# A change to a kernel

A Trainium2 kernel in Tile for eight cores. Each change is traced through the code before it is run; then its result is given, and at the end why.

## The inputs

From the reference program:

~~~python
kernel_name = 'mk_prb_d1_jaxref_r4_9bbe10'
~~~

The reference program's inputs, by name, type and shape, before any split over the cores:

~~~text
L0_attn_x: bfloat16 [2, 2048, 512]
L0_attn_Wq: bfloat16 [512, 512]
L0_attn_bq: bfloat16 [512]
L0_attn_Wk: bfloat16 [512, 64]
L0_attn_bk: bfloat16 [64]
L0_attn_Wv: bfloat16 [512, 64]
L0_attn_bv: bfloat16 [64]
L0_attn_Wo: bfloat16 [512, 512]
L0_attn_bo: bfloat16 [512]
L0_ffn_gate_w: bfloat16 [512, 8]
L0_ffn_w_gate: bfloat16 [8, 512, 352]
L0_ffn_w_up: bfloat16 [8, 512, 352]
L0_ffn_w_down: bfloat16 [8, 352, 512]
L0_ffn_sw_gate: bfloat16 [512, 704]
L0_ffn_sw_up: bfloat16 [512, 704]
L0_ffn_sw_down: bfloat16 [704, 512]
~~~

## The kernel

This version passes the check below. Parts that the changes do not touch are left out, as marked.

~~~python
import numpy as np
import ml_dtypes
import concourse.bass as bass
import concourse.tile as tile
from concourse import mybir
from concourse.libnrt import PhysicalAddress, get_dma_mask_from_physical, logical_to_physical_core_id
BF = mybir.dt.bfloat16
F32 = mybir.dt.float32
U32 = mybir.dt.uint32
ALU = mybir.AluOpType
ACTF = mybir.ActivationFunctionType
AX = mybir.AxisListType
GROUPS = [list(range(8))]
CAP = 96
NE = 8
D = 512
HT = [(0, 128), (128, 128), (256, 96)]
ST_T = [(0, 128), (128, 128), (256, 128), (384, 128), (512, 96), (608, 96)]
SHIFT = 60.0
SHIFT0 = 40.0
TORD = (3, 0, 1, 2)
NWARM = 26
# ... lines 23 to 28 stand in the diff
    bf = ml_dtypes.bfloat16
    ident = np.eye(128, dtype=np.float32)
    p = np.arange(128)
    ustrict = (p[:, None] < p[None, :]).astype(np.float32)
    ones = np.ones((128, 128), np.float32)
    tri = np.where(p[None, :] <= p[:, None], 0.0, NEG).astype(np.float32)
    bm = np.where((p[None, :] % 32) <= (p[:, None] % 32), NEG, 0.0).astype(np.float32)
    c = np.concatenate([ident, ustrict, ones, tri, bm], axis=1).astype(bf)
    a = np.zeros((4, 128, 128), np.float32)
    for j in range(4):
        for q in range(128):
            jj, ii = q // 32, q % 32
            r = ii if jj > j else ii - 1
            if r >= 0:
                a[j, r::32, q] = 1.0
    a = a.astype(bf)
# ... lines 45 to 58 stand in the diff
    with es:
        cp = es.enter_context(tc.sbuf_pool(name="consts", bufs=1))
        wk = es.enter_context(tc.sbuf_pool(name="work", bufs=2))
        dram = es.enter_context(tc.tile_pool(name="dram", bufs=1, space=bass.MemoryType.DRAM))
        one = es.enter_context(tc.sbuf_pool(name="one", bufs=1))
        ps = es.enter_context(tc.psum_pool(name="ps", bufs=2))
        psS = es.enter_context(tc.psum_pool(name="psS", bufs=5))
        psO = es.enter_context(tc.psum_pool(name="psO", bufs=1))
        def ct(shape, dt, name):
            return cp.tile(shape, dt, name=name)
        ordered = [False]
        def mmul(*a, **k):
            m = nc.tensor.matmul(*a, **k)
            if ordered[0]:
                tc.keep_in_program_order(m)
            return m
        def act(*a, **k):
            m = nc.scalar.activation(*a, **k)
            if ordered[0] and PINACT:
                tc.keep_in_program_order(m)
            return m
        def ptr(*a, **k):
            m = nc.tensor.transpose(*a, **k)
            if ordered[0]:
                tc.keep_in_program_order(m)
            return m
        pid_sp = nc.sync.partition_id()
        j_sp = nc.sync.snap(pid_sp % 4, min_val=0, max_val=3)
        warm = ct([128, 2], F32, "warm")
        nc.vector.memset(warm[:], 0.0)
        nc.scalar.activation(warm[:, 1:2], warm[:, 0:1], ACTF.Exp)
        pid_dve = nc.vector.partition_id()
        b4_dve = nc.vector.snap((pid_dve // 4) * 4, min_val=0, max_val=4)
        probe = ct([128, 16], F32, "probe")
        nc.vector.memset(probe[:], 0.0)
        nc.vector.tensor_copy(probe[:, 15:16], probe[:, bass.ds(b4_dve, 1)])
        xt = ct([128, 4, D], BF, "xt")
        xv = x[0].rearrange("(i j) d -> i j d", j=4)
        for t in TORD:
            nc.sync.dma_start(
                out=xt[:, t, :],
                in_=xv[128 * t : 128 * t + 128, bass.ds(j_sp, 1), :].rearrange("p o d -> p (o d)"),
# ... lines 101 to 103 left out
        ident, ustr, ones, tri, bmask = (cm[:, 128 * i : 128 * i + 128] for i in range(5))
# ... lines 105 to 112 left out
        wq = one.tile([128, 4, D], BF, name="wq", tag="wqQm")
        nc.sync.dma_start(out=wq[:], in_=ins["L0_attn_Wq"].rearrange("(k p) n -> p k n", p=128))
        gw = ct([128, 4, NE], BF, "gw")
        nc.sync.dma_start(out=gw[:], in_=ins["L0_ffn_gate_w"].rearrange("(k p) n -> p k n", p=128))
        base = ct([128, 16], F32, "base")
        nc.sync.dma_start(out=base[:], in_=base_d[:, :])
        amask = ct([128, 128], BF, "amask")
        lastl = nc.sync.dma_start(out=amask[:], in_=a_d[bass.ds(j_sp, 1), :, :].rearrange("o p n -> (o p) n"))
# ... lines 121 to 126 left out
        xn = ct([128, 4, D], BF, "xn")
        xnT = ct([128, 4, 512], BF, "xnT")
        xT = one.tile([128, 4, 512], BF, name="xT", tag="xTHs")
        pw = psO.tile([128, 512], F32, name="pw", tag="po")
        for i in range(NWARM):
            nc.tensor.matmul(pw[:, 128 * (i % 4) : 128 * (i % 4) + 128], ident, ident, start=True, stop=True)
        def transp1(s, dst, t, eng, keep=0):
            pt = ps.tile([128, 4, 128], BF, name="pt", tag="A")
            for k in range(4):
                nc.tensor.transpose(pt[:, k, :], s[:, t, 128 * k : 128 * k + 128], ident)
            for i in range(keep):
                tc.keep_in_program_order(
                    nc.tensor.matmul(pw[:, 128 * (i % 4) : 128 * (i % 4) + 128], ident, ident, start=True, stop=True))
            if eng is nc.scalar:
                nc.scalar.copy(dst[:, :, 128 * t : 128 * t + 128], pt[:])
            else:
                eng.tensor_copy(dst[:, :, 128 * t : 128 * t + 128], pt[:])
        pqf = {}
        def project_q(lo, n):
            nb_ = max(1, n // 128)
            qe = wk.tile([128, 4, n], BF, name=f"Qe{lo}", tag="P", bufs=3)
            if n == 128:
# ... lines 149 to 153 left out
                for g in range(4):
                    nc.scalar.activation(qe[:, g, :], pq[:, g, :], ACTF.Identity, bias=bq[:, g : g + 1])
            else:
                for g in range(4):
# ... lines 158 to 161 left out
                    nc.scalar.activation(qe[:, g, :], pq[:], ACTF.Identity, bias=bq[:, g : g + 1])
            return qe
        Q4 = ct([128, 16, 512], BF, "Q4")
        Q4v = Q4[:].rearrange("p (g h) q -> p g h q", h=4)
        for t in TORD:
# ... lines 167 to 170 left out
            nc.vector.tensor_scalar(xn[:, t, :], xt[:, t, :], mv[:, t, 0:1], rstd[:, t : t + 1],
                                    ALU.subtract, ALU.mult)
            transp1(xn, xnT, t, nc.scalar, 4)
# ... lines 174 to 177 left out
        nc.vector.tensor_scalar(kvown[:], pkv[:], bkv[:, 0:1], None, ALU.add)
        KVall = ct([128, 8, 512], BF, "KVall")
        coll = []
        with tc.collective(replica_groups=GROUPS, shared_outs=[KVall[:]], sems=1) as cc:
            (recv,) = cc.sems
            cc.remote_dma_broadcast_einops(KVall[:], kvown[:], remote_sem=recv, repeat="R p f -> S p R f")
            cc.wait_inc(recv, 16, acquire=[KVall[:]])
        Qe3 = project_q(384, 128)
        for hh in range(4):
            for r in range(4):
                if r == 3:
                    nc.scalar.copy(Q4v[32 * r : 32 * r + 32, :, hh, 384:512], Qe3[32 * hh : 32 * hh + 32, :, :])
                else:
                    nc.vector.tensor_copy(Q4v[32 * r : 32 * r + 32, :, hh, 384:512], Qe3[32 * hh : 32 * hh + 32, :, :])
        for t in range(4):
            transp1(xt, xT, t, nc.scalar)
        pcs = ps.tile([128, NE], F32, name="pcs", tag="A")
        for k in range(4):
            nc.tensor.matmul(pcs[:], ones, gw[:, k, :], start=k == 0, stop=k == 3)
        cs = ct([128, NE], F32, "cs")
        nc.scalar.copy(cs[:], pcs[:])
        plg = ps.tile([128, 4, NE], F32, name="plg", tag="A")
# ... lines 200 to 208 left out
        with tc.issue_after(lastw.ins):
            for hh in range(4):
                for r in range(4):
                    lastw2 = nc.sync.dma_start(out=Q4v[32 * r : 32 * r + 32, :, hh, 0:384],
                                               in_=Qe[32 * hh : 32 * hh + 32, :, :])
        swd = ct([128, 6, D], BF, "swd")
        wo = ct([128, 4, D], BF, "wo")
        bo = ct([128, D], BF, "bo")
        wg = ct([128, NE, 4, 352], BF, "wg")
        wu = ct([128, NE, 4, 352], BF, "wu")
        wd = ct([128, NE, 3, D], BF, "wd")
        with tc.issue_after(lastw2.ins):
            nc.sync.dma_start(out=swd[:, 0:4, :], in_=ins["L0_ffn_sw_down"][0:512, :].rearrange("(k p) n -> p k n", p=128))
            nc.sync.dma_start(out=swd[0:96, 4:6, :], in_=ins["L0_ffn_sw_down"][512:704, :].rearrange("(k p) n -> p k n", p=96))
            nc.sync.dma_start(out=bo[:], in_=ins["L0_attn_bo"].rearrange("(o n) -> o n", o=1).to_broadcast([128, D]))
            for e in range(NE):
                nc.sync.dma_start(out=wg[:, e, :, :], in_=ins["L0_ffn_w_gate"][e].rearrange("(k p) n -> p k n", p=128))
                nc.sync.dma_start(out=wu[:, e, :, :], in_=ins["L0_ffn_w_up"][e].rearrange("(k p) n -> p k n", p=128))
                nc.sync.dma_start(out=wd[:, e, 0:2, :], in_=ins["L0_ffn_w_down"][e, 0:256, :].rearrange("(k p) n -> p k n", p=128))
                nc.sync.dma_start(out=wd[0:96, e, 2, :], in_=ins["L0_ffn_w_down"][e, 256:352, :])
                if e == 0:
                    nc.sync.dma_start(out=wo[:], in_=ins["L0_attn_Wo"].rearrange("(k p) n -> p k n", p=128))
        KVb = one.tile([128, 16, 128], BF, name="KVb", tag="KVbOT")
        nc.vector.tensor_copy(
            KVb[:].rearrange("p kb (j i) -> p kb j i", j=4),
            KVall[:, bass.ds(b4_dve, 4), :].rearrange("p j (kb i) -> p kb j i", kb=16))
        KS = [ct([128, 4, 128], BF, f"KS{kv}") for kv in range(2)]
        KVr = KVb[:].rearrange("p (n r) k -> p n r k", r=4)
# ... lines 237 to 243 stand in the diff
        for b in range(2):
            for r in range(1, 4):
                nc.gpsimd.memset(Pd[b][:, r, :, 0 : 32 * r], 0.0)
        Xs = [dram.tile([NE * CAP, D], BF, name=f"Xs{h}") for h in range(2)]
        Ys = [dram.tile([NE * CAP, D], BF, name=f"Ys{h}") for h in range(2)]
        zero = one.tile([128, D], BF, name="zero", tag="sm")
        nc.vector.tensor_scalar(zero[:], KVb[:].rearrange("p a b -> p (a b)")[:, 0:512], 0.0, None, ALU.mult)
        for h in (1, 0):
            nc.gpsimd.dma_start(
# ... lines 253 to 265 stand in the diff
            posb = ct([128, 4, NE], F32, "posb")
            nc.vector.tensor_tensor(posb[:], pos[:], base[:, 0:8].unsqueeze(1).to_broadcast([128, 4, NE]), ALU.add)
            for kk in range(2):
                nc.vector.tensor_tensor(tmpo[:, kk, :, :], oh[:, kk, :, :], pos[:], ALU.mult)
            nc.vector.tensor_reduce(inw[:], tmpo[:], AX.X, ALU.add)
# ... lines 271 to 277 stand in the diff
            s0 = ct([128, 2, 4], F32, "s0")
            nc.vector.tensor_scalar(s0[:], inw[:], -100000.0, 100000.0, ALU.mult, ALU.add)
            nc.vector.tensor_tensor(s0[:], s0[:], slots[:], ALU.add)
            nc.vector.tensor_copy(sidx[:], s0[:])
            nc.vector.tensor_tensor(wts[:], wts[:], inw[:], ALU.mult)
            for h in (1, 0):
                scs = []
                for t in (2 * h + 1, 2 * h):
                    for kk in range(2):
                        sc = nc.gpsimd.indirect_dma_start(
                            out=Xs[h][:, :], out_offset=bass.IndirectOffsetOnAxis(ap=sidx[:, kk, t : t + 1], axis=0),
                            in_=xn[:, t, :], in_offset=None, bounds_check=NE * CAP - 1, oob_is_err=False)
                        for prev in scs:
                            tc.declare_no_dep(sc.ins, prev.ins, reason="distinct rows")
                        scs.append(sc)
        Qm = one.tile([128, 16, 128], BF, name="Qm", tag="wqQm")
        mneg = ct([128, 16], BF, "mneg")
        mT = ct([16, 128], BF, "mT")
        def first_tile_max():
            for g in range(4):
                kv = g // 2
                pm = ps.tile([128, 4, 128], F32, name="pm", tag="A")
                for hh in range(4):
                    mmul(pm[:, hh, :], Q4[32 * kv : 32 * kv + 32, 4 * g + hh, 0:128],
                                     kvown[32 * kv : 32 * kv + 32, 0:128], start=True, stop=True)
                sm = one.tile([128, 4, 128], F32, name="sm")
                nc.vector.tensor_tensor(sm[:], pm[:], tri.unsqueeze(1).to_broadcast([128, 4, 128]), ALU.add)
                nc.vector.tensor_reduce(mneg[:, 4 * g : 4 * g + 4], sm[:], AX.X, ALU.max, negate=True)
                yield 0.5
            pmt = ps.tile([16, 128], BF, name="pmt", tag="A")
            ptr(pmt[:], mneg[:], ident)
            nc.vector.tensor_copy(mT[:], pmt[:])
            for r in range(4):
                nc.gpsimd.dma_start(out=Qm[32 * r : 32 * r + 1, :, :], in_=mT[:])
            yield 0.2
        acc = ct([128, 4, D], F32, "acc")
        for t in range(4):
            nc.gpsimd.tensor_tensor(acc[:, t, :], xt[:, t, :], bo[:], ALU.add)
        def glu(dst, pg, n, hs):
            gu = wk.tile([128, 2, n], F32, name=f"gu{n}", tag="gu")
            nc.vector.tensor_copy(gu[:hs], pg)
            th = wk.tile([128, 256], F32, name="th")
            act(th[:hs, :n], gu[:hs, 0, :], ACTF.Tanh, scale=0.5)
            a = wk.tile([128, 256], F32, name="a")
            nc.vector.scalar_tensor_tensor(a[:hs, :n], th[:hs, :n], 1.0, gu[:hs, 0, :], ALU.add, ALU.mult)
            nc.vector.scalar_tensor_tensor(dst, a[:hs, :n], 0.5, gu[:hs, 1, :], ALU.mult, ALU.mult)
        Hs = one.tile([128, 6, 512], BF, name="Hs", tag="xTHs")
        def shared_stream():
            for i, (h0, hs) in enumerate(ST_T):
                for half in range(2):
                    pg = ps.tile([128, 2, 256], F32, name="pg", tag="A")
                    for gu, w in enumerate((swg, swu)):
                        for k in range(4):
                            mmul(pg[:hs, gu, :], w[:, k, h0 : h0 + hs], xnT[:, k, 256 * half : 256 * half + 256],
                                             start=k == 0, stop=k == 3)
                        if gu == 0:
                            yield 0.52
                    glu(Hs[:hs, i, 256 * half : 256 * half + 256], pg[:hs], 256, hs)
                    yield 0.53
            for t in range(4):
                pd = ps.tile([128, D], F32, name="pd", tag="A")
                for i, (h0, hs) in enumerate(ST_T):
                    mmul(pd[:], Hs[:hs, i, 128 * t : 128 * t + 128], swd[:hs, i, :], start=i == 0, stop=i == 5)
                    if i in (1, 3):
                        yield 0.53
                nc.vector.tensor_tensor(acc[:, t, :], acc[:, t, :], pd[:], ALU.add)
                yield 0.53
        def routed_stream(h):
            xgs, xgTs, Hes = {}, {}, {}
            def gather_in(p):
                xg = wk.tile([CAP, 2, D], BF, name="xg", tag="xg")
                nc.gpsimd.dma_start(out=xg[:], in_=Xs[h][2 * p * CAP : 2 * (p + 1) * CAP, :].rearrange("(a p) d -> p a d", p=CAP))
                xgs[p] = xg
            def turn(p):
                xg = xgs[p]
                pt = ps.tile([128, 2, 4, CAP], BF, name="ptx", tag="A")
                for a in range(2):
                    for k in range(4):
                        ptr(pt[:, a, k, :], xg[:, a, 128 * k : 128 * k + 128], ident[0:CAP, 0:CAP])
                xgT = wk.tile([128, 2, 4, CAP], BF, name="xgT")
                nc.vector.tensor_copy(xgT[:], pt[:])
                xgTs[2 * p], xgTs[2 * p + 1] = xgT[:, 0, :, :], xgT[:, 1, :, :]
            def up(e, tiles):
                if e not in Hes:
                    Hes[e] = wk.tile([128, 3, CAP], BF, name="He", bufs=3)
                i0, n = tiles[0], len(tiles)
                hs = HT[i0][1]
                pg = ps.tile([128, 2, n, CAP], F32, name="pgr", tag="A")
                for gu, w in enumerate((wg, wu)):
                    for i in tiles:
                        h0 = HT[i][0]
                        for k in range(4):
                            mmul(pg[:hs, gu, i - i0, :], w[:, e, k, h0 : h0 + hs], xgTs[e][:, k, :], start=k == 0, stop=k == 3)
                    if gu == 0 and n == 2:
                        yield 0.4
                glu(Hes[e][:hs, i0 : i0 + n, :].rearrange("p i q -> p (i q)"),
                    pg[:hs].rearrange("p g i q -> p g (i q)"), n * CAP, hs)
            def down(e):
                pd = ps.tile([CAP, D], F32, name="pdr", tag="A")
                for i, (h0, hs) in enumerate(HT):
                    mmul(pd[:], Hes[e][:hs, i, :], wd[:hs, e, i, :], start=i == 0, stop=i == 2)
                ye = wk.tile([CAP, D], BF, name="ye", tag="y")
                nc.vector.tensor_copy(ye[:], pd[:])
                nc.sync.dma_start(out=Ys[h][e * CAP : (e + 1) * CAP, :], in_=ye[:])
            gather_in(0)
            gather_in(1)
            turn(0)
            yield 0.45
            for e in range(NE):
                yield from up(e, (0, 1))
                yield 0.4
                if e % 2 == 0 and e + 2 < NE:
                    turn(e // 2 + 1)
                    if e + 4 < NE:
                        gather_in(e // 2 + 2)
                    yield 0.45
                yield from up(e, (2,))
                yield 0.4
                if e:
                    down(e - 1)
                    yield 0.8
# ... lines 399 to 416 stand in the diff
            tiles = [psS.tile([128, 512], F32, name="pS", tag="S") for _ in range(4)]
            def mm(o, l, rr, start, stop):
                mmul(o, l, rr, start=start, stop=stop, skip_group_check=diag)
            views = []
            for r in range(4):
                w = 128 - 32 * r if diag else 128
                views.append((tiles[r][:, 0 : 4 * w].rearrange("p (h q) -> p h q", h=4), w))
# ... lines 424 to 455 stand in the diff
                    mmul(po[:, hh, :], P[:, r, hh, :], Vs[:, 4 * n + r, kv, :],
# ... lines 457 to 466 stand in the diff
            while tails:
                t, g, ob = tails.pop(0)
# ... lines 469 to 486 stand in the diff
                    replica_groups=GROUPS, shared_outs=ev2, sems=2, alternate_barrier_sems=True)), ev2]
            cc = coll[0]
            ev = coll[1][t % 2]
            recv = cc.sems[t % 2]
            for arm in tc.SwitchCoreId([mybir.EngineType.Pool], n=256):
                rank = arm.logical % 8
                node = arm.node_id_4
                first = arm.logical - rank
# ... lines 495 to 501 stand in the diff
                        get_dma_mask_from_physical(logical_to_physical_core_id(first + r, node), dst_phys).bit_count()
                        for r in range(8))
                    cc.wait_inc(recv, total, acquire=[ev])
            views_out[t] = ev
        def emit_store(t):
            ev = views_out[t]
            for b in range(2):
                nc.sync.dma_start(
                    out=out[b].rearrange("(i j) d -> i j d", j=4)[128 * t : 128 * t + 128, :, :],
                    in_=ev[:, 4 * b : 4 * b + 4, :])
        def all_ffn():
            fm = first_tile_max()
            for i, c in enumerate(shared_stream()):
                yield c
                if 8 <= i <= 24 and i % 4 == 0:
                    yield next(fm)
            for h in (1, 0):
                yield from routed_stream(h)
                for tt in (2 * h + 1, 2 * h):
                    fetch(tt)
                    ready.append(tt)
        stack = es.enter_context(ExitStack())
        ready = []
        quads = [(t, g, n) for t in (3, 2, 1, 0) for g in range(4) for n in range(t + 1)]
        cost = [1.35 if n == t else 2.3 for t, g, n in quads]
        ffn = all_ffn()
        FTOT = 12 * 1.05 + 4 * 1.6 + 2.2 + 2 * (16 * 0.8 + 8 * 0.4 + 4 * 0.45)
        FEND = 0.96
        budget = 0.0
        done = 0.0
# ... lines 532 to 538 stand in the diff
            v2 = scores(*qq)
            Ps.append(pbuf(*qq))
            softexp(*qq, v2, Ps[-1], range(4))
        start_quad(quads[0])
        Vs = ct([128, 16, 2, 33], BF, "Vs")
        nc.gpsimd.memset(Vs[:, :, :, 32:33], 1.0)
        for hb in range(2):
            pv = psS.tile([128, 8, 128], BF, name="pv", tag="S")
            for k8 in range(8):
                nc.tensor.transpose(pv[:, k8, :], KVb[:, hb * 8 + k8, :], ident)
            nc.vector.tensor_copy(Vs[:, hb * 8 : hb * 8 + 8, :, 0:32],
                                  pv[:, :, 64:128].rearrange("p k (v d) -> p k v d", v=2))
        for _ in range(3):
            done += next(ffn)
        start_quad(quads[1])
        nmean = ct([128, 4], F32, "nmean")
        nmi = nc.vector.tensor_scalar(nmean[:], mv[:, :, 0], -1.0, None, ALU.mult)
        tc.keep_in_program_order(nmi)
        lg = ct([128, 4, NE], F32, "lg")
        top = ct([128, 4, 8], F32, "top")
        tix = ct([128, 4, 8], U32, "tix")
        pe_ = ct([128, 4, NE], F32, "pe_")
        nb = ct([128, 4], F32, "nb")
        ssum = ct([128, 4], F32, "ssum")
        for t in range(4):
            lgi = nc.vector.scalar_tensor_tensor(lg[:, t, :], cs[:], nmean[:, t : t + 1], plg[:, t, :], ALU.mult, ALU.add)
# ... lines 565 to 568 left out
        nc.vector.scalar_tensor_tensor(nb[:], top[:, :, 0], -1.0, rstd[:], ALU.mult, ALU.mult)
        for t in range(4):
            nc.scalar.activation(pe_[:, t, :], lg[:, t, :], ACTF.Exp, bias=nb[:, t : t + 1], scale=rstd[:, t : t + 1])
# ... lines 572 to 574 left out
        nc.vector.tensor_tensor(dl[:], dl[:], rstd[:], ALU.mult)
        nc.scalar.activation(p2[:], dl[:], ACTF.Exp)
        nc.vector.tensor_reduce(ssum[:], pe_[:], AX.X, ALU.add)
        wts = ct([128, 2, 4], F32, "wts")
        nc.vector.reciprocal(wts[:, 0, :], ssum[:])
        nc.vector.tensor_tensor(wts[:, 1, :], p2[:], wts[:, 0, :], ALU.mult)
        tif = ct([128, 2, 4], F32, "tif")
        nc.vector.tensor_copy(tif[:], tix[:, :, 0:2].rearrange("p t k -> p k t"))
        oh = ct([128, 2, 4, NE], F32, "oh")
        for kk in range(2):
            nc.vector.tensor_tensor(
                oh[:, kk, :, :], tif[:, kk, :].unsqueeze(2).to_broadcast([128, 4, NE]),
                base[:, 8:16].unsqueeze(1).to_broadcast([128, 4, NE]), ALU.is_equal)
        mm = ct([128, 4, NE], BF, "mm")
        mpre = ct([128, 4, NE], BF, "mpre")
        nc.vector.tensor_tensor(mm[:], oh[:, 0, :, :], oh[:, 1, :, :], ALU.add)
        for t in (0, 2):
            nc.vector.memset(mpre[:, t, :], 0.0)
            nc.vector.tensor_copy(mpre[:, t + 1, :], mm[:, t, :])
        gidx = ct([128, 2, 4], U32, "gidx")
# ... lines 595 to 600 stand in the diff
            while live and done < budget:
                c = next(ffn, None)
                if c is None:
                    live = False
                    break
                done += c
        for qi, (t, g, n) in enumerate(quads):
# ... lines 608 to 614 stand in the diff
                router_tail()
            if nxt:
                P2 = pbuf(*nxt)
                Ps.append(P2)
                softexp(*nxt, v2, P2, (0, 1))
            fill(0.5 * amount)
            if nxt:
                softexp(*nxt, v2, P2, (2, 3))
            fill(0.5 * amount)
            if qi == nq - 1:
                out_transpose()
# ... lines 626 to 650 stand in the diff
~~~

## The check

Each version is built for the chip and then run in the instruction-level simulator with its race detector on. The run must end, and the outputs must be finite and agree with the reference within bounds. A version can fail by a data race, a semaphore race, a deadlock, NaN or inf, wrong values, a read of memory that it has not written, or a refusal by the build. The simulator fills memory that was never written with NaN and refuses most reads of bytes that still belong to an earlier tile. Tile gives a tile its slot at its first write; tiles of one tag take their slots in the order in which the code first writes them, while other ready work may be reordered; a deadlock over slots is found when the kernel is built.

## Change 1, to the kernel above

~~~diff
--- before.py
+++ after.py
@@ -23,6 +23,7 @@
 PINACT = False
 SCALE = float(1.0 / np.sqrt(32.0))
 NEG = -1e30
+FORCE = 0
 def input_shard_spec():
     return {"L0_attn_x": ("core_a", None, None)}
 def _consts():
@@ -45,14 +46,18 @@
     base = np.zeros((128, 16), np.float32)
     base[:, :8] = CAP * np.arange(8)[None, :]
     base[:, 8:] = np.arange(8)[None, :]
-    return c, a, base
+    pos = 128 * (np.arange(4)[None, None, :, None]) + 4 * (p % 32)[None, None, None, :] + (p // 32)[None, None, None, :]
+    dm = np.where(pos <= 4 * p[None, :, None, None] + np.arange(4)[:, None, None, None], 0.0, NEG)
+    dm = dm.reshape(4, 128, 512).astype(bf)
+    return c, a, base, dm
 def kernel(tc, ins, outs):
     nc = tc.nc
     out = outs[0]
     x = ins["L0_attn_x"]
-    c_np, a_np, base_np = _consts()
+    c_np, a_np, base_np, dm_np = _consts()
     c_d = nc.inline_tensor(c_np, name="c_main")
     a_d = nc.inline_tensor(a_np, name="c_amask")
+    dm_d = nc.inline_tensor(dm_np, name="c_dmask")
     base_d = nc.inline_tensor(base_np, name="c_base")
     from contextlib import ExitStack
     es = ExitStack()
@@ -237,7 +242,8 @@
         for kv in range(2):
             for r in range(4):
                 nc.vector.tensor_copy(KS[kv][32 * r : 32 * r + 32, :, :], KVr[32 * kv : 32 * kv + 32, :, r, :])
-        nbias = ct([128, 2], F32, "nbias")
+        nbias = ct([128, 3], F32, "nbias")
+        nc.gpsimd.memset(nbias[:, 2:3], 0.0)
         nc.gpsimd.memset(nbias[:, 0:1], -SHIFT)
         nc.gpsimd.memset(nbias[:, 1:2], -SHIFT0)
         Pd = [ct([128, 4, 4, 128], BF, f"Pd{b}") for b in range(2)]
@@ -253,13 +259,17 @@
                 out=Xs[h][:, :].rearrange("(a p) d -> p a d", p=128),
                 in_=zero[:].unsqueeze(1).to_broadcast([128, NE * CAP // 128, D]),
             )
+        slots = ct([128, 2, 4], F32, "slots")
+        posv = ct([128, 2, 4], F32, "posv")
+        wfull = ct([128, 2, 4], F32, "wfull")
+        inws = ct([128, 2], BF, "inws")
+        rcall = ct([128, 4, 4, 4], F32, "rcall")
         def router_tail():
             ppos = ps.tile([128, 4 * NE], F32, name="ppos", tag="A")
             mmul(ppos[:], ustr, mm[:].rearrange("p t e -> p (t e)"), start=True, stop=False)
             mmul(ppos[:], ones, mpre[:].rearrange("p t e -> p (t e)"), start=False, stop=True)
             pos = ct([128, 4, NE], F32, "pos")
             nc.vector.tensor_copy(pos[:], ppos[:].rearrange("p (t e) -> p t e", e=NE))
-            slots = ct([128, 2, 4], F32, "slots")
             inw = ct([128, 2, 4], F32, "inw")
             tmpo = ct([128, 2, 4, NE], F32, "tmpo")
             sidx = ct([128, 2, 4], U32, "sidx")
@@ -271,7 +281,12 @@
             for kk in range(2):
                 nc.vector.tensor_tensor(tmpo[:, kk, :, :], oh[:, kk, :, :], posb[:], ALU.mult)
             nc.vector.tensor_reduce(slots[:], tmpo[:], AX.X, ALU.add)
+            nc.vector.tensor_copy(posv[:], inw[:])
+            nc.vector.tensor_copy(wfull[:], wts[:])
             nc.vector.tensor_scalar(inw[:], inw[:], float(CAP), None, ALU.is_lt)
+            with nc.allow_low_precision("counts up to 4"):
+                for h in range(2):
+                    nc.vector.tensor_reduce(inws[:, h : h + 1], inw[:, :, 2 * h : 2 * h + 2], AX.XY, ALU.add)
             g0 = ct([128, 2, 4], F32, "g0")
             nc.vector.tensor_tensor(g0[:], slots[:], inw[:], ALU.mult)
             nc.vector.tensor_copy(gidx[:], g0[:])
@@ -399,18 +414,20 @@
             down(NE - 1)
             yield 0.8
         ygs = {}
-        def fetch(t):
+        def fetch(t, idx=None):
+            idx = gidx if idx is None else idx
             ygs[t] = wk.tile([128, 2, D], BF, name="yg2", tag="yg")
             for kk in range(2):
                 nc.gpsimd.indirect_dma_start(
                     out=ygs[t][:, kk, :], out_offset=None, in_=Ys[t // 2][:, :],
-                    in_offset=bass.IndirectOffsetOnAxis(ap=gidx[:, kk, t : t + 1], axis=0))
-        def combine(t, kk):
-            nc.vector.scalar_tensor_tensor(acc[:, t, :], ygs[t][:, kk, :], wts[:, kk, t : t + 1], acc[:, t, :], ALU.mult, ALU.add)
+                    in_offset=bass.IndirectOffsetOnAxis(ap=idx[:, kk, t : t + 1], axis=0))
+        def combine(t, kk, w=None):
+            w = wts if w is None else w
+            nc.vector.scalar_tensor_tensor(acc[:, t, :], ygs[t][:, kk, :], w[:, kk, t : t + 1], acc[:, t, :], ALU.mult, ALU.add)
         OTa = one.tile([128, 4, 4, 128], BF, name="OTa", tag="KVbOT")
         OT = [OTa[:, t, :, :] for t in range(4)]
         dcount = [0]
-        def scores(t, g, n):
+        def scores(t, g, n, mrow=None):
             kv = g // 2
             q0 = 128 * t
             diag = n == t
@@ -424,32 +441,32 @@
             for r in (3, 2, 1, 0):
                 v, w = views[r]
                 pr = slice(32 * r, 32 * r + 32)
-                mm(v, KS[kv][pr, n, :], Q4[pr, 4 * g : 4 * g + 4, q0 + 128 - w : q0 + 128], True, not diag)
+                mm(v, KS[kv][pr, n, :], Q4[pr, 4 * g : 4 * g + 4, q0 + 128 - w : q0 + 128], True, not diag and mrow is None)
             if diag:
                 for r in (3, 2, 1, 0):
                     v, w = views[r]
                     pr = slice(32 * r, 32 * r + 32)
-                    mm(v[:, :, 0:32], amask[pr, :], bmask[pr, :].rearrange("p (h q) -> p h q", h=4), False, t != 0)
-            if t == 0:
+                    mm(v[:, :, 0:32], amask[pr, :], bmask[pr, :].rearrange("p (h q) -> p h q", h=4), False, mrow is None)
+            if mrow is not None:
                 for r in (3, 2, 1, 0):
                     v, w = views[r]
-                    mm(v, ones[32 * r : 32 * r + 1, :], Qm[32 * r : 32 * r + 1, 4 * g : 4 * g + 4, 128 - w : 128], False, True)
+                    mm(v, ones[32 * r : 32 * r + 1, :], mrow[32 * r : 32 * r + 1, 4 * g : 4 * g + 4, 128 - w : 128], False, True)
             return views
         def pbuf(t, g, n):
             if n == t:
                 dcount[0] += 1
                 return Pd[dcount[0] % 2]
             return wk.tile([128, 4, 4, 128], BF, name="P", tag="P", bufs=3)
-        def softexp(t, g, n, views, P, rs):
+        def softexp(t, g, n, views, P, rs, bias=None):
             for r in rs:
                 v, w = views[r]
                 act(P[:, r, :, 128 - w : 128], v, ACTF.Exp,
-                                     bias=nbias[:, 1:2] if t == 0 else nbias[:, 0:1], scale=SCALE)
+                    bias=bias if bias is not None else nbias[:, 1:2] if t == 0 else nbias[:, 0:1], scale=SCALE)
         pos_ = {}
-        def values(t, g, n, P):
+        def values(t, g, n, P, own=None):
             kv = g // 2
             if n == 0:
-                pos_[0] = psO.tile([128, 4, 33], F32, name="po", tag="po")
+                pos_[0] = psO.tile([128, 4, 33], F32, name="po", tag="po") if own is None else own
             po = pos_[0]
             for r in range(4):
                 for hh in range(4):
@@ -457,10 +474,10 @@
                                      start=n == 0 and r == 0 and hh == 0, stop=n == t and r == 3 and hh == 3,
                                      skip_group_check=True)
             if n == t:
-                rc = wk.tile([128, 4], F32, name="rc")
-                nc.vector.reciprocal(rc[:], po[:, :, 32])
+                rc = rcall[:, t, g, :]
+                nc.vector.reciprocal(rc, po[:, :, 32])
                 ob = wk.tile([128, 4, 32], BF, name="ob")
-                nc.vector.tensor_tensor(ob[:], po[:, :, 0:32], rc[:].unsqueeze(2).to_broadcast([128, 4, 32]), ALU.mult)
+                nc.vector.tensor_tensor(ob[:], po[:, :, 0:32], rc.unsqueeze(2).to_broadcast([128, 4, 32]), ALU.mult)
                 tails.append((t, g, ob))
         tails = []
         def out_transpose():
@@ -469,18 +486,121 @@
                 pot = ps.tile([128, 128], BF, name="pot", tag="A")
                 ptr(pot[:], ob[:].rearrange("p h d -> p (h d)"), ident)
                 nc.vector.tensor_copy(OT[t][:, g, :], pot[:])
-        views_out = {}
-        def emit_final(t):
+        fins = {}
+        def make_fin(t):
             pp = ps.tile([128, D], F32, name="pp", tag="A")
             for g in range(4):
                 mmul(pp[:], OT[t][:, g, :], wo[:, g, :], start=g == 0, stop=g == 3)
-            fin = wk.tile([128, D], BF, name="fin")
-            nc.vector.tensor_tensor(fin[:], acc[:, t, :], pp[:], ALU.add)
+            if t not in fins:
+                fins[t] = wk.tile([128, D], BF, name="fin")
+            nc.vector.tensor_tensor(fins[t][:], acc[:, t, :], pp[:], ALU.add)
+        def exact_attention(h):
+            QmX = Hs[:].rearrange("p a b -> p (a b)")[:, 0:2048].rearrange("p (h q) -> p h q", h=16)
+            dm = one.tile([128, 4, 128], BF, name="dm", tag="sm")
+            nc.sync.dma_start(out=dm[:], in_=dm_d[bass.ds(j_sp, 1), :, :].rearrange("o p (r k) -> (o p) r k", r=4))
+            for t in (2 * h + 1, 2 * h):
+                rm = wk.tile([128, 16, 16], F32, name="rm", tag="a")
+                for g in range(4):
+                    kv = g // 2
+                    for n in range(t + 1):
+                        for r in range(4):
+                            pr = slice(32 * r, 32 * r + 32)
+                            px = ps.tile([128, 4, 128], F32, name="px", tag="A")
+                            for hh in range(4):
+                                mmul(px[:, hh, :], Q4[pr, 4 * g + hh, 128 * t : 128 * t + 128], KS[kv][pr, n, :],
+                                     start=True, stop=True)
+                            if n == t:
+                                nc.vector.tensor_tensor(px[:], px[:], dm[:, r, :].unsqueeze(1).to_broadcast([128, 4, 128]), ALU.add)
+                            nc.vector.tensor_reduce(rm[:, 4 * n + r, 4 * g : 4 * g + 4], px[:], AX.X, ALU.max)
+                mx = wk.tile([128, 16], BF, name="mx")
+                nc.vector.tensor_reduce(mx[:], rm[:, 0 : 4 * t + 4, :].rearrange("p k h -> p h k"), AX.X, ALU.max, negate=True)
+                pmx = ps.tile([16, 128], BF, name="pmx", tag="A")
+                ptr(pmx[:], mx[:], ident)
+                mTx = wk.tile([16, 128], BF, name="mTx")
+                nc.vector.tensor_copy(mTx[:], pmx[:])
+                for r in range(4):
+                    nc.gpsimd.dma_start(out=QmX[32 * r : 32 * r + 1, :, :], in_=mTx[:])
+                for g in range(4):
+                    kv = g // 2
+                    own = ps.tile([128, 4, 33], F32, name="pox", tag="A")
+                    P = KVall[:].rearrange("p a (h q) -> p a h q", h=4)[:, 0:4]
+                    for n in range(t + 1):
+                        diag = n == t
+                        for r in range(4):
+                            w = 128 - 32 * r if diag else 128
+                            pr = slice(32 * r, 32 * r + 32)
+                            hs4 = slice(4 * g, 4 * g + 4)
+                            px = ps.tile([128, 4, w], F32, name="px", tag="A")
+                            mmul(px[:], KS[kv][pr, n, :], Q4[pr, hs4, 128 * t + 128 - w : 128 * t + 128],
+                                 start=True, stop=False, skip_group_check=diag)
+                            if diag:
+                                mmul(px[:, :, 0:32], amask[pr, :], bmask[pr, :].rearrange("p (h q) -> p h q", h=4),
+                                     start=False, stop=False, skip_group_check=True)
+                            mmul(px[:], ones[32 * r : 32 * r + 1, :], QmX[32 * r : 32 * r + 1, hs4, 128 - w : 128],
+                                 start=False, stop=True, skip_group_check=diag)
+                            if w < 128:
+                                nc.vector.memset(P[:, r, :, 0 : 128 - w], 0.0)
+                            act(P[:, r, :, 128 - w : 128], px[:], ACTF.Exp, bias=nbias[:, 2:3], scale=SCALE)
+                        values(t, g, n, P, own)
+                    out_transpose()
+        def overflow_experts(h):
+            for p in (1, 2):
+                iw = wk.tile([128, 2, 4], F32, name="iw")
+                up_ = wk.tile([128, 2, 4], F32, name="up_")
+                nc.vector.tensor_scalar(up_[:], posv[:], float(CAP * (p + 1)), None, ALU.is_lt)
+                nc.vector.scalar_tensor_tensor(iw[:], posv[:], float(CAP * p), up_[:], ALU.is_ge, ALU.mult)
+                sl = wk.tile([128, 2, 4], F32, name="sl")
+                nc.vector.tensor_scalar(sl[:], slots[:], float(-CAP * p), None, ALU.add)
+                gx = wk.tile([128, 2, 4], F32, name="gx")
+                nc.vector.tensor_tensor(gx[:], sl[:], iw[:], ALU.mult)
+                gi = wk.tile([128, 2, 4], U32, name="gi")
+                nc.vector.tensor_copy(gi[:], gx[:])
+                nc.vector.tensor_scalar(up_[:], iw[:], -100000.0, 100000.0, ALU.mult, ALU.add)
+                nc.vector.tensor_tensor(up_[:], up_[:], sl[:], ALU.add)
+                si = wk.tile([128, 2, 4], U32, name="si")
+                nc.vector.tensor_copy(si[:], up_[:])
+                nc.vector.tensor_tensor(iw[:], iw[:], wfull[:], ALU.mult)
+                for t in (2 * h + 1, 2 * h):
+                    for kk in range(2):
+                        nc.gpsimd.indirect_dma_start(
+                            out=Xs[h][:, :], out_offset=bass.IndirectOffsetOnAxis(ap=si[:, kk, t : t + 1], axis=0),
+                            in_=xn[:, t, :], in_offset=None, bounds_check=NE * CAP - 1, oob_is_err=False)
+                for _ in routed_stream(h):
+                    pass
+                for t in (2 * h + 1, 2 * h):
+                    fetch(t, gi)
+                    for kk in range(2):
+                        combine(t, kk, iw)
+        def verify(h):
+            nonlocal_ordered = ordered[0]
+            okb = wk.tile([128, 32], F32, name="okb")
+            rcv = rcall[:, 2 * h : 2 * h + 2, :, :].rearrange("p t g h -> p (t g h)")
+            nc.vector.tensor_scalar(okb[:], rcv, 1e-30, None, ALU.is_ge)
+            okc = wk.tile([128, 32], F32, name="okc")
+            nc.vector.scalar_tensor_tensor(okc[:], rcv, 1e30, okb[:], ALU.is_le, ALU.mult)
+            okv = wk.tile([128, 1], BF, name="okv")
+            with nc.allow_low_precision("counts up to 32"):
+                nc.vector.tensor_reduce(okv[:], okc[:], AX.X, ALU.add)
+            pf = ps.tile([1, 1], F32, name="pf", tag="A")
+            mmul(pf[:], okv[:], ones[:, 0:1], start=True, stop=False)
+            mmul(pf[:], inws[:, h : h + 1], ones[:, 0:1], start=False, stop=True)
+            fl = ct([1, 1], U32, f"fl{h}")
+            nc.vector.tensor_copy(fl[:], pf[:])
+            ordered[0] = False
+            cnt = nc.values_load(fl[0:1, 0:1], min_val=0, max_val=128 * 36, skip_runtime_bounds_check_because="a sum of 128 counts up to 36")
+            with tc.If(cnt != 128 * 36 + FORCE, preferred_fallthrough_block=False):
+                exact_attention(h)
+                overflow_experts(h)
+                for t in (2 * h + 1, 2 * h):
+                    if t in fins:
+                        make_fin(t)
+            ordered[0] = nonlocal_ordered
+        views_out = {}
+        def send(t):
             if t in (3, 1):
                 if t == 3:
                     ev2 = [KVall[:], sgu[:].rearrange("p g k n -> p (g k n)")[:, 0:4096].rearrange("p (r d) -> p r d", r=8)]
                 else:
-                    stack.close()
                     ev2 = [wtile[:].rearrange("p e k n -> p (e k n)")[:, 0:4096].rearrange("p (r d) -> p r d", r=8)
                            for wtile in (wg, wu)]
                 coll[:] = [stack.enter_context(tc.collective(
@@ -495,7 +615,7 @@
                 dst_phys = logical_to_physical_core_id(first, node)
                 dst = PhysicalAddress.from_phys(dst_phys, node_id=node)
                 cc.remote_dma(
-                    ev[:, rank, :], fin[:], remote_sem=recv, pid=dst.pnc, routing_id=dst.rid,
+                    ev[:, rank, :], fins[t][:], remote_sem=recv, pid=dst.pnc, routing_id=dst.rid,
                     dma_engine_mask=get_dma_mask_from_physical(arm.pa.phys, dst_phys))
                 if rank == 0:
                     total = sum(
@@ -532,7 +652,6 @@
         live = True
         prev = None
         ended = None
-        sent = {}
         ordered[0] = True
         Ps = []
         def start_quad(qq):
@@ -595,6 +714,7 @@
         nq = len(quads)
         since = None
         stored = []
+        checked = None
         def fill(amount):
             nonlocal live, done, budget
             budget += amount
@@ -608,7 +728,7 @@
             amount = cost[qi] / (FEND * sum(cost)) * FTOT
             nxt = quads[qi + 2] if qi + 2 < nq else None
             if nxt:
-                v2 = scores(*nxt)
+                v2 = scores(*nxt, Qm if nxt[0] == 0 else None)
             out_transpose()
             values(t, g, n, Ps.pop(0))
             if qi == 0:
@@ -626,25 +746,33 @@
             if since is None and 2 in ready:
                 since = qi
             if since is not None:
-                plan = {3: ("c", 3, 0), 4: ("c", 3, 1), 5: ("c", 2, 0), 6: ("c", 2, 1)}
-                todo = plan.get(qi - since)
-                if todo:
-                    combine(todo[1], todo[2])
-                for tt, after in ((3, 5), (2, 7)):
-                    if tt not in sent and t < tt and qi >= since + after and len(sent) == 3 - tt:
-                        emit_final(tt)
-                        sent[tt] = qi
-                        break
-                for tt in list(sent):
-                    if sent[tt] == qi - 2:
-                        emit_store(tt)
-                        stored.append(tt)
+                if qi == since + 3:
+                    combine(3, 0)
+                    combine(3, 1)
+                if qi == since + 4:
+                    combine(2, 0)
+                    combine(2, 1)
+                if not checked and t < 2 and qi >= since + 5 and not tails:
+                    verify(1)
+                    checked = qi
+                if checked:
+                    for tt in (3, 2):
+                        if qi == checked + 4 - tt:
+                            make_fin(tt)
+                            send(tt)
+                            if tt == 2:
+                                stack.close()
+                        if qi == checked + 6 - tt:
+                            emit_store(tt)
+                            stored.append(tt)
         fill(1000.0)
-        for t in (3, 2, 1, 0):
-            if t not in sent:
-                for kk in range(2):
-                    combine(t, kk)
-                emit_final(t)
-            if t not in stored:
-                emit_store(t)
+        assert checked and len(stored) == 2
+        for t in (1, 0):
+            for kk in range(2):
+                combine(t, kk)
+            make_fin(t)
+        verify(0)
+        for t in (1, 0):
+            send(t)
+            emit_store(t)
         stack.close()
~~~

### Trace

1. The diff, hunk by hunk.
- `FORCE = 0` is added. `_consts` gains `dm` [4,128,512] BF, held as `dm_d` in DRAM.
- `nbias` grows to 3 columns, the third zeroed.
- `slots` moves out of `router_tail`. `posv`, `wfull`, `inws` (BF [128,2]) and `rcall` [128,4,4,4] F32 are new constants.
- `router_tail` saves positions and weights and counts the in-capacity picks.
- `fetch`, `combine`, `scores`, `softexp` and `values` gain optional arguments. `rc` becomes a slice of `rcall`.
- `emit_final` splits into `make_fin` and `send`.
- `exact_attention`, `overflow_experts` and `verify` are new. They use tags `sm`, `a`, `A`, `xg`, `xgT`, `He`, `gu`, `th`, `y`, `yg`, and reuse `Hs` and `KVall` as scratch.
- The main loop schedules `combine`, `verify(1)`, `make_fin`, `send`, `stack.close()` and `emit_store` anew. The tail runs `verify(0)`.

2. Sizes. `dm` is 1024 B in tag `sm`, whose other tile `sm` is 2048 B. `rm` is 16*16*4 = 1024 B, equal to tile `a` (256 F32). `rcall` is 256 B. Growth is small and no total can be formed from the printed lines.

3. The flag count. `okv` sums 32 flags (2 tiles * 4 groups * 4 heads), at most 32, exact in BF. `inws` is at most 2*2 = 4. The two matmuls into `pf` sum 128 partitions: 4096 + 512 = 4608 = `128 * 36`. `inws` is written by `router_tail` after `ALU.is_lt` forms `inw`, and `wfull` copies `wts` before it is multiplied by `inw`. Without overflow the branch is skipped at run time, and the arithmetic is right.

4. Is `rcall` complete at `verify(1)`? The guard is `t < 2 and ... not tails`. Quads go 3, 2, 1, 0, so all values of t = 3 and 2 have been traced, and empty `tails` means their `OT` entries are written. `verify(0)` follows the last `out_transpose`. Both reads have writers.

5. When does `verify(1)` run? Costs total 16*1.35 + 24*2.3 = 76.8. `FTOT` is 12.6 + 6.4 + 2.2 + 35.6 = 56.8. Each quad adds 56.8/(0.96*76.8) = 0.7704 per unit of cost.
The shared part yields 12.6 + 6.36 + 2.2 = 21.16, and `routed_stream(1)` yields 17.8, giving 38.96. Cumulative cost reaches 50.85 at qi = 24, so the budget is 39.17 and the generator passes `ready.append(2)` there: since = 24.
The check needs qi >= 29, t < 2 and no tails. At qi = 29 (t=1, n=1) a tail is pending. At qi = 30 (t=1, n=0) it is empty, so checked = 30. Then send(3) is at 31, send(2) at 32, stores at 33 and 34, all below 40, so the assertion holds.

6. Where does `routed_stream(0)` stand at qi = 30? Cumulative cost is 62.75 and the budget 48.34, which is 9.38 into that stream. Its yields run: 0.45; e0 to 2.10; e1 to 4.10; e2 to 6.55; e3 to 8.55; e4 to 8.95, 9.35, then 9.80 after `turn(3)`. Since 9.35 < 9.38, it stops at 9.80. Left-out or unseen statements could move this by a yield or so, but the stream only ends near 0.96 of all cost, so it is half done in any case.

7. Which tiles does the stopped stream still hold? `xgT = wk.tile([128, 2, 4, CAP], BF, name="xgT")` takes the pool's `bufs=2`. xgT(2) is still to be read by `up(4, (2,))` and `up(5, ...)`. xgT(3) is to be read by `up(6, ...)` and `up(7, ...)`. Those matmuls are traced after `verify(1)`, in later calls of `fill`. So both `xgT` slots are occupied. He3 and He4 are also held, out of 3. The `xg` slots are free, since `turn(3)` has run, and no tag `A` tile of the stream is held.

8. What does the conditional ask for? `overflow_experts(1)` drives `for _ in routed_stream(h): pass`. Its `turn(0)` writes a fresh `xgT` in the same tag of the same pool `wk`. That tile needs a slot from xgT(2) or xgT(3). The body is built whatever `cnt` will be at run time.

9. Could the outer reads go first? The `with tc.If(...)` body is scheduled as one unit with nothing from outside interleaved, so `up(4, (2,))` cannot run between the conditional's instructions. It is traced after the conditional, and its matmuls are pinned by `tc.keep_in_program_order(m)` because `ordered[0]` is restored to True at the end of `verify`. The only relief would be a scheduler that hoists later matmuls, with the qi = 31 scores and values in front of them, across the whole conditional; no printed line provides for that. So the inner write waits for a release that depends on instructions behind the conditional, and the conditional cannot finish before the write: a slot cycle.

10. Does the conclusion rest on the exact yield? Earlier, after `turn(2)` at e = 2, xgT(1) and xgT(2) are both held until e = 3 finishes its ups, and xg(3) holds one `xg` slot as well. At 8.95 or 9.35, before `turn(3)`, xgT(2) holds one slot and xg(3) one `xg` slot. The inner `gather_in(0)` and `gather_in(1)` write two `xg` tiles while only one slot is free, so they are likely blocked there too. Neighbouring stops therefore lock as well.

11. Remaining places. In `exact_attention`, `own` holds one `A` slot and `px` rotates through the other; at stop 9.80 that suffices. Scratch in `KVall` is read out into `KVb` long before and is next received into by `send(2)`, traced after the branch. `Hs` has its last reader in `shared_stream`, finished before h = 1. `dm` is added on VectorE with only one PSUM input, as the Trainium skill's PSUM page permits. `verify(0)` runs after `fill(1000.0)`, when no stream is live, so it has no such cycle.

12. Weighing. Numbers and dependencies of the skipped path are sound. The fault met first is the slot cycle on `xgT` inside the first conditional, found while scheduling, independent of the data. The remaining doubt is possible hoisting over the conditional. The forecast is a deadlock over tile slots at build.

Verdict before the run: it deadlocks (chance of passing: 27 in 100).

### Result

The version deadlocked.

~~~text
concourse.bass_interp.DeadlockException: Deadlock detected!
Tile xgT_4391 (needed by I-2614, BassTileConditionalBlock from kernel.py::591) is waiting for a slot of tag 'xgT' (without tag= or offset=, a tile's tag is its name) of pool 'work' (bufs=2); all of that tag's slots are held by xgT_2413, xgT_2594.
If the tiles on a line above must be live at the same time, raise bufs= for their tag or give some of them another tag.
Core 0, ins I-5325, InstMatmult from kernel.py::76 deadlocked waiting for instruction I-4345, InstReciprocal from kernel.py::478 to complete in instruction I-5325
Core 0, ins I-5325, InstMatmult from kernel.py::76 deadlocked waiting for instruction I-4347, InstTensorTensor from kernel.py::480 to complete in instruction I-5325
Core 0, ins I-5325, InstMatmult from kernel.py::76 deadlocked waiting for instruction I-4343, InstMatmult from kernel.py::76 to start in instruction I-5325
Core 0, ins I-5325, InstMatmult from kernel.py::76 deadlocked waiting for instruction I-4342, InstMatmult from kernel.py::76 to start in instruction I-5325
Core 0, ins I-5326, InstMatmult from kernel.py::76 deadlocked waiting for instruction I-4345, InstReciprocal from kernel.py::478 to complete in instruction I-5326
Core 0, ins I-5326, InstMatmult from kernel.py::76 deadlocked waiting for instruction I-4347, InstTensorTensor from kernel.py::480 to complete in instruction I-5326
Core 0, ins I-5326, InstMatmult from kernel.py::76 deadlocked waiting for instruction I-4343, InstMatmult from /op
~~~

## Trying a fix

Steps 7 to 9 found it: xgT_4391 lacks a slot; xgT_2413 and xgT_2594 fill bufs=2. The branch needs its own xgT and He storage; KVall is idle scratch, so SBUF stays unchanged. Also, `values` leaks `own` through `pos_[0]`; I-5325's waits on line 478 fit.

~~~diff
--- before.py
+++ after.py
@@ -358,5 +358,5 @@
                 nc.vector.tensor_tensor(acc[:, t, :], acc[:, t, :], pd[:], ALU.add)
                 yield 0.53
-        def routed_stream(h):
+        def routed_stream(h, spare=None):
             xgs, xgTs, Hes = {}, {}, {}
             def gather_in(p):
@@ -370,10 +370,18 @@
                     for k in range(4):
                         ptr(pt[:, a, k, :], xg[:, a, 128 * k : 128 * k + 128], ident[0:CAP, 0:CAP])
-                xgT = wk.tile([128, 2, 4, CAP], BF, name="xgT")
+                if spare is None:
+                    xgT = wk.tile([128, 2, 4, CAP], BF, name="xgT")
+                else:
+                    o = 8 * CAP * (p % 2)
+                    xgT = spare[:, o : o + 8 * CAP].rearrange("p (a k c) -> p a k c", a=2, k=4)
                 nc.vector.tensor_copy(xgT[:], pt[:])
                 xgTs[2 * p], xgTs[2 * p + 1] = xgT[:, 0, :, :], xgT[:, 1, :, :]
             def up(e, tiles):
                 if e not in Hes:
-                    Hes[e] = wk.tile([128, 3, CAP], BF, name="He", bufs=3)
+                    if spare is None:
+                        Hes[e] = wk.tile([128, 3, CAP], BF, name="He", bufs=3)
+                    else:
+                        o = 16 * CAP + 3 * CAP * (e % 3)
+                        Hes[e] = spare[:, o : o + 3 * CAP].rearrange("p (i q) -> p i q", i=3)
                 i0, n = tiles[0], len(tiles)
                 hs = HT[i0][1]
@@ -466,7 +474,7 @@
         def values(t, g, n, P, own=None):
             kv = g // 2
-            if n == 0:
-                pos_[0] = psO.tile([128, 4, 33], F32, name="po", tag="po") if own is None else own
-            po = pos_[0]
+            if n == 0 and own is None:
+                pos_[0] = psO.tile([128, 4, 33], F32, name="po", tag="po")
+            po = pos_[0] if own is None else own
             for r in range(4):
                 for hh in range(4):
@@ -566,5 +574,5 @@
                             out=Xs[h][:, :], out_offset=bass.IndirectOffsetOnAxis(ap=si[:, kk, t : t + 1], axis=0),
                             in_=xn[:, t, :], in_offset=None, bounds_check=NE * CAP - 1, oob_is_err=False)
-                for _ in routed_stream(h):
+                for _ in routed_stream(h, KVall[:].rearrange("p a b -> p (a b)")):
                     pass
                 for t in (2 * h + 1, 2 * h):
~~~

The inner stream takes 2 * 768 + 3 * 288 = 2400 of the 4096 BF elements of `KVall`, so it asks for no `xgT` or `He` slot, and the outer accumulator survives the branch. `xg` still uses its tag, whose slots are free after `turn(3)`. Remaining risks are another slot held in the block, a limit on accesses to `KVall` there, and faults in the later sends that the deadlock hid. Passing is more likely than not. Chance of passing: 70 in 100.

The patched version passed the check.

The run confirms that the build finds slots for the branch; it was not run on a chip. The patch cures the slot cycle and loses no part of the change. Inside the branch the new `xgT` and `He` views overlap the bytes of `KVall` that `exact_attention` uses as `P`, so their writes there wait for the last reads of `P`. No run tested the `pos_[0]` hunk alone, and the values that the branch computes under overflow are unproven. `xg` still shares its tag with the suspended stream, so that request rests on the stop after `turn(3)` and is another place to mend.

## Why change 1 failed

The deciding rule: a conditional block is scheduled as one unit, so each slot that it requests must be obtainable without an instruction ordered behind it. It follows from conditional blocks being discrete for scheduling and from the code's `bufs=2`. Before the change no conditional drove `routed_stream`, and one stream ended before the next began. The second rule: Python state set while a branch is built stays set for the code after it, whichever way the branch goes at run time.

On a chip. The build stops while the instructions are being ordered, so no program exists and nothing reaches a chip.

The trace in hindsight. The forecast was right, by the right cause; steps 7 to 9 decided it. Steps 5 and 6 hold on a recount: since = 24, checked = 30, and a stop at 9.80.

The stop at 8.95 lies inside `up(4, (0, 1))`, where the suspended stream holds a tile `pgr` of tag `A`; the branch needs both slots, for `own` and `px`, which is a lock that step 10 does not name. This stop was not run.

The result settles step 9's doubt: nothing hoisted the outer readers past the conditional. Step 11's reuse of `KVall` and `Hs` is not contradicted by the patched version. Space in step 2 rested on unformed totals, and the step overlooks `zero`, a third tile of tag `sm`.

Step 12 is false at "Numbers and dependencies of the skipped path are sound". `verify(1)` is traced between the n = 0 and n = 1 values of one group, and the branch's call of `values` sets `pos_[0]` to `own` while the kernel is built. The n = 1 matmuls of qi = 31 would therefore go to `own` and not to the `psO` tile that holds the n = 0 part, even when the branch is skipped. The patched version keeps `own` out of `pos_[0]`. The deadlock came before any output could be compared.

To carry over. When a conditional block allocates pool tiles, for instance through a helper of which another instance is suspended, count the slots of each shared tag held by tiles whose last readers come after the block. Check also which Python variables the helper leaves changed for the code after the block.
